# A change to a kernel

A Trainium2 kernel in raw Bass. Each change is traced through the code before it is run; then its result is given, and at the end why.

## The inputs

From the reference program:

~~~python
kernel_name = 'mk_seq_postln_d2_jaxref_r8_54e96c'
~~~

The reference program's inputs, by name, type and shape:

~~~text
L0_attn_x: float32 [2, 512, 512]
L0_attn_Wq_down: float32 [512, 64]
L0_attn_Wq_up: float32 [64, 512]
L0_attn_Wq_rope: float32 [512, 8192]
L0_attn_Wkv_down: float32 [512, 64]
L0_attn_Wk_up: float32 [64, 512]
L0_attn_Wv_up: float32 [64, 512]
L0_attn_Wk_rope: float32 [512, 64]
L0_attn_Wo: float32 [512, 512]
L0_ffn_w1: float32 [1376, 512]
L0_ffn_w3: float32 [1376, 512]
L0_ffn_w2: float32 [512, 1376]
L0_ffn_lora_A1: float32 [16, 512]
L0_ffn_lora_B1: float32 [1376, 16]
L0_ffn_lora_A3: float32 [16, 512]
L0_ffn_lora_B3: float32 [1376, 16]
L0_ffn_lora_A2: float32 [16, 1376]
L0_ffn_lora_B2: float32 [512, 16]
L1_attn_Wq: float32 [512, 4096]
L1_attn_Wk: float32 [512, 1024]
L1_attn_Wv: float32 [512, 1024]
L1_attn_Wo: float32 [4096, 512]
L1_ffn_weight: float32 [512, 512]
L1_ffn_bias: float32 [512]
L1_ffn_centroids: float32 [64, 512]
L1_ffn_assignments: int32 [512]
~~~

## The kernel

This version passes the check below. Parts that the changes do not touch are left out, as marked.

~~~python
import math
from contextlib import ExitStack
import concourse.bass as bass
from concourse import mybir
F32 = mybir.dt.float32
F32R = mybir.dt.float32r
ACT = mybir.ActivationFunctionType
ALU = mybir.AluOpType
AXX = mybir.AxisListType.X
P = 128
T = 1024
NB = 2
S = T // NB
D = 512
DC = D // P
TT = T // P
ST = S // P
# ... lines 18 to 20 left out
ROPE = 64
GH = 4
NG = NH0 // GH
PARTS = 2
CROWS = 3 * HD0
MROW = 96
KC0 = ROPE + HD0
# ... lines 28 to 32 left out
def mla_stage(nc, ctx, dram, sb, groups=NG):
    SCALE = float((HD0 + ROPE) ** -0.5)
    own = ExitStack()
    with own:
        def buf(name, shape, dt=F32):
            return own.enter_context(nc.sbuf_tensor(name, shape, dt))
        def sem(name):
            return ctx.enter_context(nc.semaphore(name))
        w_raw = buf("w_raw", [P, DC, 2, P])
        w_hi = buf("w_hi", [P, DC, 2, P], F32R)
        w_lo = buf("w_lo", [P, DC, 2, P], F32R)
        Q1 = sb["Q1"]
        Q2 = sb["Q2"]
        K1 = sb["K1"]
        K2 = sb["K2"]
        KX = sb["KX"]
        probs = buf("probs", [P, GH, ST, S])
        p_parts = buf("p_parts", [P, 2, GH, PAIRED, S], F16)
        p_hi, p_lo = p_parts[:, 0, :, :, :], p_parts[:, 1, :, :, :]
        w_up = buf("w_up", [P, 2 * D])
        v_rest = buf("v_rest", [P, PAIRED, GH, HD0])
        o_sum = buf("o_sum", [P, ST, GH, HD0])
        row_max = buf("row_max", [P, ST, GH])
        mrow = sb["mrow"]
        oT = buf("oT", [P, S])
        recip = buf("recip", [P, ST, GH, 1])
        V_slot, V_parts, V, O, ident = sb["V_slot"], sb["V_parts"], sb["V"], sb["X"], sb["ident"]
        ps_score = [own.enter_context(nc.psum_tensor(f"ps_score{i}", [P, 2, S], F32)) for i in range(2)]
        ps_max = [own.enter_context(nc.psum_tensor(f"ps_max{i}", [P, S], F32)) for i in range(2)]
        ps_x = own.enter_context(nc.psum_tensor("ps_x", [P, S], F32))
        ps_o = own.enter_context(nc.psum_tensor("ps_o", [P, S], F32))
        w_in = sem("wq_in")
        w_step = sem("wq_step")
# ... lines 66 to 73 left out
        max_taken = sem("max_taken")
        max_turned = sem("max_turned")
        row_made = sem("row_made")
        row_in = sem("row_in")
        scored = sem("scored")
        exped = sem("exped")
        p_high = sem("p_high")
        p_low = sem("p_low")
        v_step = sem("v_step")
        v_in = sem("v_in")
        pv_made = sem("pv_made")
        o_taken = sem("o_taken")
        o_turned = sem("o_turned")
        r_made = sem("r_made")
        o_made = sem("o_made")
        x_in = [sem(f"x_in{c}") for c in range(DC)]
        down_in = sem("w_down_in")
        up_in = sem("w_up_in")
        krope_in = sem("w_krope_in")
        x_split = sem("x_split")
        job_made = sem("job_made")
        job_high = sem("job_high")
# ... lines 96 to 102 stand in the diff
        parts_out = [sem(f"parts_out{m}") for m in range(DC)]
        gate_sp, gate_pool = sb["gate_sp"], sb["gate_pool"]
        jobs = [("c", 0, b) for b in range(NB)]
        jobs += [(k, m, b) for m in range(DC) for k in "qk" for b in range(NB)]
        N_R = len(jobs)
        jobs += [("r", 0, b) for b in range(NB)]
# ... lines 109 to 115 stand in the diff
        halves = probs[:, :, :, :].bitcast(F32R).rearrange("p j t s -> p (j t s)").rearrange(
            "p (r m t) -> p r m t", r=2, m=DC)
        hi = {"q": sb["X"][:, :, :].bitcast(F32R).rearrange("p t n -> p (t n)").rearrange("p (m t) -> p m t", m=DC),
              "k": halves[:, 0, :, :]}
        lo = {"q": Q1[:, :, :, :].rearrange("p b j s -> p (b j s)").rearrange("p (m t) -> p m t", m=DC),
              "k": halves[:, 1, :, :]}
        xT = p_parts[:, :, :, :, :].bitcast(F32).rearrange("p r j t s -> p (r j t s)").rearrange("p (c t) -> p c t", c=DC)
# ... lines 123 to 130 stand in the diff
            "p0 p1 T p2 v3 v2 v1 v0 m00 m01 s00 m02 q0 m03 m10 q1 q2 m11 "
            "m12 s01 m13 s10 m20 s11 m21 s20 m22 o m23 s21 m30 m31 s30 m32 s31 m33")
        ACT_ORDER = step_list(
            "w A x00 h0 t B x01 x10 "
            "x11 h1 x20 x21 h2 x30 h3 x31")
        DVE_ORDER = step_list(
            "a m00 m01 m02 m03 m10 m11 m12 m13 "
            "b m20 m21 m22 m23 m30 m31 o m32 m33")
        tiles = [at[0] for kind, at in PE_ORDER if kind == "v"]
        V_FIRST, V_LAST = tiles[0], tiles[-1]
        FIRST_PAIRED = [t for t in tiles if t < PAIRED][0]
        w_view = dram["w_qrope"].rearrange("(c p) n -> p c n", p=P)
        block = own.enter_context(nc.Block())
        def run(engine, body):
            body(0, True, groups == 1)
            if groups > 2:
                with engine.Fori(1, groups - 1) as g:
                    body(g, False, False)
            if groups > 1:
                body(groups - 1, False, True)
        @block.sync
        def _(sp):
            def load_w(g):
                sp.dma_start(w_raw[:, :, :, :].rearrange("p c a n -> p c (a n)"),
                             w_view[:, :, bass.ds(g * 2 * P, 2 * P)]).then_inc(w_in, 16)
            def rows(tile, src, g, b, row, parts, landed):
                at = ROPE + row * HD0
                sp.dma_start(tile[at:at + parts * HD0, b, :, :].bitcast(F32),
                             dram[src][bass.ds(g * GH, GH), 0:parts * HD0, b * S:(b + 1) * S].rearrange("h r t -> r h t"))\
                  .then_inc(landed, 16)
            def max_keys(g, b):
                rows(KX, "content_k", g, b, 0, 1, max_in[b])
            def content(g, b):
                rows(Q2, "content_q", g, b, 0, 1, max_in[b])
                rows(Q2, "content_q", g, b, 1, 2, content_in[b])
                rows(K2, "content_k", g, b, 0, 2, content_in[b])
                rows(K2, "content_k", g, b, 2, 1, content_in[b])
            def copy_q(n, b):
                sp.wait_ge(q_high, 2 * n + 2)
                sp.dma_start(Q1[0:ROPE, b, :, :].bitcast(F32), Q2[0:ROPE, b, :, :].bitcast(F32)).then_inc(q_copied[b], 16)
            sp.dma_start(w_down, dram["w_down"].rearrange("(c p) n -> p c n", p=P)).then_inc(down_in, 16)
            for c in range(DC):
                sp.dma_start(xT[:, c, :], dram["xT"][c * P:(c + 1) * P, :]).then_inc(x_in[c], 16)
            sp.dma_start(w_up[0:LAT, 0:D], dram["w_qup"]).then_inc(up_in, 16)
            sp.dma_start(w_up[LAT:P, :], dram["w_kvup"]).then_inc(up_in, 16)
            sp.dma_start(w_krope, dram["w_krope"].rearrange("(c p) n -> p c n", p=P)).then_inc(krope_in, 16)
            load_w(0)
            def store(m):
                for i, k in enumerate("qk"):
                    n = NB + 2 * NB * m + NB * i + NB - 1
                    sp.wait_ge(job_high, n + 1)
                    sp.wait_ge(job_low, n + 1 - NB)
                    for r, part in enumerate((hi[k], lo[k])):
# ... lines 184 to 198 stand in the diff
                sp.wait_ge(parts_out[m], 64)
            def body(g, first, last):
                for b in range(NB):
                    n = 2 * g + b
                    sp.wait_ge(row_made, n + 1)
                    sp.dma_start(Q2[MROW:MROW + 1, b, :, :].bitcast(F32), mrow[0:GH, :].bitcast(F32)).then_inc(row_in, 16)
                    if not last:
                        max_keys(g + 1, b)
                    if b == 0 and not last:
                        sp.wait_ge(w_split, 2 * g + 2)
                        sp.sem_inc(gate_sp, 1)
                        load_w(g + 1)
                    if not (last and b == 1):
                        copy_q(n + 1, 1 - b)
                    if not last:
                        sp.wait_ge(scored, 8 * (n + 1))
                        sp.sem_inc(gate_sp, 1)
                        content(g + 1, b)
            run(sp, body)
        @block.gpsimd
        def _(pool):
            def split_w(g, pair):
                if pair == 0:
                    pool.wait_ge(w_in, 16 * (g + 1))
                pool.wait_ge(w_split, 2 * g + pair)
                pool.wait_ge(q_made, 4 * g - 1 + pair)
                pool.sem_inc(gate_pool, 1)
                pool.tensor_copy(w_hi[:, :, pair, :], w_raw[:, :, pair, :]).then_inc(w_step, 1)
                pool.wait_ge(w_step, 2 * g + pair + 1)
                pool.tensor_tensor(w_lo[:, :, pair, :], w_raw[:, :, pair, :], w_hi[:, :, pair, :],
                                   ALU.subtract).then_inc(w_split, 1)
            def values(g, b, n, first):
                if not first:
                    pool.wait_ge(pv_made, n - 1)
                    pool.sem_inc(gate_pool, 1)
                def heads(t, count):
                    return V[:, b * ST + t:b * ST + t + count, bass.ds(g * GH * HD0, GH * HD0)].rearrange(
                        "p t (h d) -> p t h d", h=GH)
# ... lines 237 to 247 left out
                pool.sem_inc(gate_pool, 1)
                pool.tensor_tensor(v_rest[:, :, :, :], v_rest[:, :, :, :], part(V_parts, 1), ALU.subtract).then_inc(v_step, 1)
                pool.wait_ge(v_step, 4 * n + 4)
                pool.sem_inc(gate_pool, 1)
                pool.tensor_copy(part(V_parts, 2), v_rest[:, :, :, :]).then_inc(v_in, 1)
            def low_p(n, j):
                pool.wait_ge(p_high, GH * n + j + 1)
                pool.sem_inc(gate_pool, 1)
                pool.tensor_tensor(p_lo[:, j, :, :], probs[:, j, 0:PAIRED, :], p_hi[:, j, :, :], ALU.subtract)\
                    .then_inc(p_low, 1)
            def body(g, first, last):
                for b in range(NB):
                    n = 2 * g + b
                    if b == 0 and not last:
                        split_w(g + 1, 0)
                    if first and b == 0:
                        pool.wait_ge(job_high, len(jobs))
                        pool.sem_inc(gate_pool, 1)
                    low_p(n, 0)
                    if b == 0 and not last:
                        split_w(g + 1, 1)
# ... lines 269 to 297 stand in the diff
                                   ALU.subtract).then_inc(w_split, 1)
            for b in range(NB):
                pool.wait_ge(rope_low, b + 1)
                pool.tensor_copy(K2[0:ROPE, b, 1:GH, :], K2[0:ROPE, b, 0:1, :].broadcast_to([ROPE, GH - 1, S]))\
                    .then_inc(rope_spread, 1)
            run(pool, body)
        @block.scalar
        def _(act):
            def high(n, b, pair, src=ps_x):
                act.wait_ge(q_made, 2 * n + pair + 1)
                for k in range(2):
                    ins = act.activation(Q2[0:ROPE, b, 2 * pair + k, :], src[k * ROPE:(k + 1) * ROPE, :], ACT.Copy)
                ins.then_inc(q_high, 1)
            def exp(n, j, half):
                act.wait_ge(scored, 8 * n + 2 * j + half + 1)
                act.activation(probs[:, j, 2 * half:2 * half + 2, :], ps_score[half][:, :, :], ACT.Exp,
                               scale=SCALE).then_inc(exped, 1)
            def high_p(n, j):
                act.wait_ge(exped, 8 * n + 2 * j + 1)
                act.activation(p_hi[:, j, :, :], probs[:, j, 0:PAIRED, :], ACT.Copy).then_inc(p_high, 1)
# ... lines 318 to 326 stand in the diff
                if kind == "c":
                    out = cT[:, b * S:(b + 1) * S]
                elif kind == "r":
                    out = K1[:, b, :]
                elif kind == "v":
                    out = V[:, m, :]
                else:
                    out = hi[kind][:, m, b * S:(b + 1) * S]
                act.activation(out, bank(n), ACT.Copy).then_inc(job_high, 1)
                if kind == "r":
# ... lines 337 to 353 stand in the diff
                for b in range(NB):
                    n = 2 * g + b
                    more = not (last and b == 1)
                    before = not (first and b == 0)
# ... lines 358 to 363 stand in the diff
                                act.wait_ge(row_in, 16 * n)
                            act.activation(mrow[0:GH, :], ps_max[0][0:GH, :], ACT.Copy, scale=-1.0,
                                           bias=EXP_SHIFT / SCALE).then_inc(row_made, 1)
                        if kind == "t" and before:
                            take_o(n - 1)
                        if kind == "x":
                            exp(n, at[0], at[1])
                        if kind == "h":
                            high_p(n, at[0])
                        if kind == "B" and more:
                            high(n + 1, 1 - b, 1)
            run(act, body)
            take_o(2 * groups - 1)
        @block.vector
        def _(dve):
            def low(n, b, pair, src=ps_x):
                dve.wait_ge(q_high, 2 * n + pair + 1)
                for k in range(2):
                    ins = dve.tensor_tensor(Q1[ROPE:P, b, 2 * pair + k, :], src[k * ROPE:(k + 1) * ROPE, :],
                                            Q2[0:ROPE, b, 2 * pair + k, :], ALU.subtract)
                ins.then_inc(q_low, 1)
            def take_max(n, j, t):
                dve.wait_ge(max_made, 16 * n + 4 * j + t + 1)
                dve.tensor_reduce(row_max[:, t, j:j + 1], ps_max[t % 2][:, :], axis=AXX, op=ALU.max)\
                   .then_inc(max_taken, 1)
            def normalise(g, b, n):
                dve.wait_ge(o_turned, n + 1)
                outs = ps_x[:, :].rearrange("p (u m) -> p u m", u=ST * GH)
                dve.reciprocal(recip[:, :, :, :].rearrange("p t h a -> p (t h) a"), outs[:, :, VP * HD0:VP * HD0 + 1])\
                   .then_inc(r_made, 1)
                dve.tensor_reduce(o_sum[:, :, :, :].rearrange("p t h d -> p (t h) d"),
                                  outs[:, :, 0:VP * HD0].rearrange("p u (d k) -> p u d k", k=VP), axis=AXX, op=ALU.add)\
                   .then_inc(r_made, 1)
                dve.wait_ge(r_made, 2 * n + 2)
                dve.tensor_tensor(O[:, b * ST:(b + 1) * ST, bass.ds(g * GH * HD0, GH * HD0)].rearrange(
                    "p t (h d) -> p t h d", h=GH), o_sum[:, :, :, :],
                    recip[:, :, :, :].broadcast_to([P, ST, GH, HD0]), ALU.mult).then_inc(o_made, 1)
            def rope_keys(b):
                n = N_R + b
# ... lines 403 to 412 stand in the diff
                dve.wait_ge(x_split, 2 * c + 1)
                dve.tensor_tensor(sb["xl"][:, c, :], xT[:, c, :], sb["xh"][:, c, :], ALU.subtract).then_inc(x_split, 1)
            for n in range(NB, N_R):
                kind, m, b = jobs[n]
                dve.wait_ge(job_high, n + 1)
                dve.tensor_tensor(lo[kind][:, m, b * S:(b + 1) * S], bank(n), hi[kind][:, m, b * S:(b + 1) * S],
                                  ALU.subtract).then_inc(job_low, 1)
            rope_keys(0)
            for pair in range(2):
                dve.wait_ge(parts_out[pair], 64)
                low(0, 0, pair, (ps_x, ps_o)[pair])
# ... lines 424 to 431 stand in the diff
                for b in range(NB):
                    n = 2 * g + b
                    more = not (last and b == 1)
                    for kind, at in DVE_ORDER:
                        if kind == "a" and more:
                            low(n + 1, 1 - b, 0)
                        if kind == "m" and more:
                            take_max(n + 1, at[0], at[1])
                        if kind == "b" and more:
                            low(n + 1, 1 - b, 1)
                        if kind == "o" and not (first and b == 0):
                            normalise(g - 1 + b, 1 - b, n - 1)
            run(dve, body)
            normalise(groups - 1, 1, 2 * groups - 1)
            dve.wait_ge(o_made, 2 * groups)
        @block.tensor
        def _(pe):
            def queries(g, b, pair, third, out=ps_x):
                if b == 0 and third == 0:
                    pe.wait_ge(w_split, 2 * g + pair + 1)
                w, x = ((w_hi, "xh"), (w_lo, "xh"), (w_hi, "xl"))[third]
                for c in range(DC):
                    last = pe.matmul(out[:, :], w[:, c, pair, :], sb[x][:, c, b * S:(b + 1) * S],
                                     start=third == c == 0, stop=third == 2 and c == DC - 1)
                if third == 2:
                    last.then_inc(q_made, 1)
            def max_scores(g, b, n, j, t, wait_free=True):
# ... lines 459 to 466 left out
                pe.matmul(ps_max[t % 2][:, :], Q2[0:KC0, b, j, t * P:(t + 1) * P], KX[0:KC0, b, j, :],
                          start=True, stop=True).then_inc(max_made, 1)
            def scores(g, n, b, j, half, wait_free=True):
# ... lines 470 to 476 left out
                for k in range(2):
# ... lines 478 to 480 left out
                    last = pe.matmul(ps_score[half][:, k, :], K2[0:MROW + 1, b, j, t * P:(t + 1) * P],
                                     Q2[0:MROW + 1, b, j, :], start=False, stop=True)
                last.then_inc(scored, 1)
            def outputs(n, b, t):
                if t == V_FIRST:
                    pe.wait_ge(exped, 8 * (n + 1))
                    pe.wait_ge(v_in, 2 * n + 2)
                if t >= PAIRED:
                    for j in range(GH):
                        pe.matmul(ps_o[32 * j:32 * (j + 1), :], V_slot[:, b, t - PAIRED, j, :], probs[:, j, t, :],
                                  start=t == V_FIRST, stop=False)
                    return
                if t == FIRST_PAIRED:
                    pe.wait_ge(p_low, GH * (n + 1))
                for part in (p_hi, p_lo):
                    for j in range(GH):
                        last = pe.matmul(ps_o[32 * j:32 * (j + 1), :], V_parts[:, b, t, j, :], part[:, j, t, :],
                                         start=False, stop=t == V_LAST and part is p_lo)
                if t == V_LAST:
                    last.then_inc(pv_made, 1)
            def turn_o(n):
                pe.wait_ge(o_taken, n + 1)
# ... lines 503 to 524 stand in the diff
                                     start=True, stop=True)
                elif kind == "k":
                    last = pe.matmul(out, w_up[LAT:P, m * P:(m + 1) * P], cT[LAT:P, b * S:(b + 1) * S],
                                     start=True, stop=True)
                else:
                    last = pe.matmul(out, cT[LAT:P, m * P:(m + 1) * P], w_up[LAT:P, D:2 * D],
                                     start=True, stop=True)
                last.then_inc(job_made, 1)
            pe.wait_ge(down_in, 16)
            for c in range(DC):
                pe.wait_ge(x_in[c], 16)
                for b in range(NB):
                    last = pe.matmul(bank(b), w_down[:, c, :], xT[:, c, b * S:(b + 1) * S],
                                     start=c == 0, stop=c == DC - 1)
                    if c == DC - 1:
                        last.then_inc(job_made, 1)
            pe.wait_ge(up_in, 32)
            pe.wait_ge(job_high, NB)
            for n in range(NB, N_R):
                job(n)
            job(N_R)
            pe.wait_ge(x_split, 2 * DC)
            for pair in range(2):
                pe.wait_ge(job_high, N_R - 4 + pair + 1)
                pe.wait_ge(job_low, N_R - 4 + pair + 1 - NB)
                for third in range(3):
                    queries(0, 0, pair, third, (ps_x, ps_o)[pair])
# ... lines 552 to 578 stand in the diff
                                else:
                                    pe.wait_ge(o_made, n - 1)
                            queries(g + b, 1 - b, 0, at[0])
                        if kind == "T":
                            pe.wait_ge(max_taken, 16 * (n + 1))
                            for t in range(ST):
                                ins = pe.transpose(ps_max[0][0:GH, t * P:(t + 1) * P], row_max[:, t, :], ident[:, :])
# ... lines 586 to 597 stand in the diff
                            if more:
                                pe.wait_ge(q_low, 2 * n + 4)
                            else:
                                pe.wait_ge(o_made, n - 1)
                            turn_o(n - 1)
                        if kind == "q" and more:
                            if at[0] == 0:
                                pe.wait_ge(q_low, 2 * n + 3)
                            queries(g + b, 1 - b, 1, at[0])
            run(pe, body)
            for t in tiles:
                outputs(2 * groups - 1, 1, t)
            pe.wait_ge(o_made, 2 * groups - 1)
            turn_o(2 * groups - 1)
EPS = 1e-5
HID = 1376
HT = 11
HP = HT * P
RANK = 16
LORA_SCALE = 2.0
NKV = 8
GQ = 4
# ... lines 620 to 622 left out
def merge_heads_stage(nc, ctx, dram, sb, ffn):
    own = ExitStack()
    with own:
        def sem(name):
            return ctx.enter_context(nc.semaphore(name))
        X, ident = sb["X"], sb["ident"]
        x = own.enter_context(nc.sbuf_tensor("x_sb", [P, TT, D], F32))
        wo = own.enter_context(nc.sbuf_tensor("wo0_sb", [P, DC, D], F32))
        oT = own.enter_context(nc.sbuf_tensor("oT0", [P, 2, DC, P], F32))
# ... lines 632 to 654 left out
        def _(pe):
# ... lines 656 to 663 left out
            for t in range(TT):
                if t + 1 < TT:
# ... lines 666 to 669 left out
                for c in range(DC):
                    last = pe.matmul(made[t % 2][:, :], oT[:, t % 2, c, :], wo[:, c, :], start=c == 0, stop=c == DC - 1)
                last.then_inc(y_made, 1)
        @block.scalar
        def _(act):
            for t in range(TT):
# ... lines 676 to 678 left out
                act.activation(oT[:, t % 2, :, :], turned[t % 2][:, :, :], ACT.Copy).then_inc(o_taken, 1)
# ... lines 680 to 685 left out
        def _(dve):
            for t in range(TT):
# ... lines 688 to 695 left out
            dve.wait_ge(counted, TT)
            dve.wait_ge(ffn["lora_low"], 5)
def norm_stage(nc, ctx, name, sb, round, out=None, ahead=None):
    own = ExitStack()
    with own:
        X, ident = sb["X"], sb["ident"]
        stats = sb["stats"]
        moments = own.enter_context(nc.sbuf_tensor(name + "moments", [P, TT, 2], F32))
        dev = own.enter_context(nc.sbuf_tensor(name + "dev", [P, TT], F32))
# ... lines 705 to 707 left out
        if not round:
            for s in ("eps_set", "mean_var", "rooted", "inverse", "normed", "x_turned", "high", "low"):
                sb["norm_" + s] = ctx.enter_context(nc.semaphore("norm_" + s))
# ... lines 711 to 714 left out
        base = round * TT
        block = own.enter_context(nc.Block())
        @block.vector
        def _(dve):
            dve.memset(eps[:, :], EPS).then_inc(eps_set, 1)
            for t in range(TT):
# ... lines 721 to 724 left out
            for t in range(TT):
                dve.tensor_scalar(X[:, t, :], X[:, t, :], moments[:, t, 0:1], dev[:, t:t + 1],
                                  ALU.subtract, ALU.mult).then_inc(normed, 1)
            if out is None:
                for t in range(TT):
# ... lines 730 to 732 left out
                dve.wait_ge(low, base + TT)
        @block.scalar
        def _(act):
            act.wait_ge(eps_set, round + 1)
            act.activation(unused[:, :], eps[:, :], ACT.Sqrt)
            act.wait_ge(mean_var, base + TT)
            act.activation(dev[:, :], moments[:, :, 1], ACT.Sqrt, bias=eps[:, 0:1]).then_inc(rooted, 1)
            if out is None:
                for t in range(TT):
                    act.wait_ge(x_turned, base + t + 1)
                    act.activation(sb["xh"][:, :, t * P:(t + 1) * P], turned[t % 4][:, :, :], ACT.Copy)\
                       .then_inc(high, 1)
        @block.tensor
        def _(pe):
            if out is None:
                for t in range(TT):
# ... lines 749 to 755 left out
        def _(sp):
            if ahead is not None:
                ahead(sp)
            if out is not None:
                rows = out.rearrange("(t p) n -> p t n", p=P)
                for t in range(TT):
                    sp.wait_ge(normed, base + t + 1)
                    sp.dma_start(rows[:, t, :], X[:, t, :]).then_inc(stored, 16)
                sp.wait_ge(stored, 16 * TT)
# ... lines 765 to 769 left out
def swiglu_memory(nc, own, ctx):
# ... lines 771 to 773 left out
    def sem(name):
        m[name] = ctx.enter_context(nc.semaphore("ffn_" + name))
    buf("raw", [P, RAW, W13 + D])
    buf("w_hi", [P, RING, 2, DC, P], F32R)
# ... lines 778 to 800 left out
def swiglu_lora_high(act, m):
    act.wait_ge(m["lora_in"], 64)
    act.activation(m["a_hi"][:, :, :], m["a_raw"][:, :, :], ACT.Copy).then_inc(m["lora_high"], 1)
    act.activation(m["b2"][:, :], m["b2_raw"][:, :], ACT.Copy).then_inc(m["lora_high"], 1)
    act.activation(m["a2"][:, :], m["a2_raw"][:, :], ACT.Copy).then_inc(m["lora_high"], 1)
    for i in range(2):
        act.activation(m["b"][:, i, :], m["b_raw"][:, i, :], ACT.Copy).then_inc(m["lora_high"], 1)
def swiglu_lora_low(dve, m, part):
# ... lines 809 to 812 left out
    elif part == 1:
        out, raw, high = m["b2"][rows[1], :], m["b2_raw"][rows[1], :], m["b2"][rows[1], :]
    elif part == 2:
# ... lines 816 to 820 left out
def swiglu_w_high(act, m, s):
    act.wait_ge(m["raw_in"][s % RAW], 16 * (s // RAW + 1))
    act.activation(m["w_hi"][:, s % RING, :, :, :].rearrange("p i c n -> p (i c n)"), m["raw"][:, s % RAW, 0:W13],
                   ACT.Copy).then_inc(m["w_high"], 1)
def swiglu_w_low(pool, m, s):
    pool.wait_ge(m["w_high"], s + 1)
    pool.tensor_tensor(m["w_lo"][:, s % RING, :, :, :].rearrange("p i c n -> p (i c n)"), m["raw"][:, s % RAW, 0:W13],
                       m["w_hi"][:, s % RING, :, :, :].rearrange("p i c n -> p (i c n)"), ALU.subtract)\
        .then_inc(m["w_low"], 1)
AHEAD = 2
def swiglu_stage(nc, ctx, dram, sb, mem):
    own = ExitStack()
    with own:
        def buf(name, shape, dt=F32):
            return own.enter_context(nc.sbuf_tensor("ffn_" + name, shape, dt))
        def sem(name):
            return ctx.enter_context(nc.semaphore("ffn_" + name))
        X, xh, xl = sb["X"], sb["xh"], sb["xl"]
        w_hi, w_lo, raw = mem["w_hi"], mem["w_lo"], mem["raw"]
# ... lines 840 to 883 left out
        def _(act):
            for s, (half, m) in enumerate(STEPS):
                if m == 0:
                    act.wait_ge(u_made, half + 1)
                    act.activation(u[:, :], ps_u[0:SLOTS, :], ACT.Copy, scale=LORA_SCALE).then_inc(u_high, 1)
# ... lines 889 to 891 left out
                act.activation(w2_hi[:, s % RING, :], raw[:, s % RAW, W13:W13 + D], ACT.Copy).then_inc(w2_high, 1)
# ... lines 893 to 903 left out
                act.activation(g_hi[:, s % 2, :], g[:, s % 2, :], ACT.Copy).then_inc(g_high, 1)
        @block.vector
        def _(dve):
# ... lines 907 to 944 left out
            dve.wait_ge(counted, TT)
        @block.tensor
        def _(pe):
# ... lines 948 to 964 left out
            def project(s, half, m):
                pe.wait_ge(w_low, s + 1)
                w = (w_hi, w_lo)
# ... lines 968 to 1023 left out
def gqa_stage(nc, ctx, dram, sb, mem):
    own = ExitStack()
    with own:
        def buf(name, shape, dt=F32):
            return own.enter_context(nc.sbuf_tensor(name, shape, dt))
        def psum(name, shape):
            return own.enter_context(nc.psum_tensor(name, shape, F32))
        def sem(name):
            return ctx.enter_context(nc.semaphore("gqa_" + name))
# ... lines 1033 to 1040 left out
        V = buf("v1", [P, NB, ST, P])
# ... lines 1042 to 1045 left out
        O = [buf(f"o_{k}", [P, NB, GQ, S], F32R) for k in ("hi", "lo")]
# ... lines 1047 to 1085 left out
        first_splits = [([w[:, i] for w in parts], raw[:, i], count)
                        for i in range(2) for parts, raw, count in ((wkv, wkv_raw, wkv_split), (wq, wq_raw, wq_split))]
# ... lines 1088 to 1116 left out
        def _(pool):
# ... lines 1118 to 1125 left out
            def split(parts, raw, count, at_step):
                pool.sem_inc(gate_pool, 1)
                hi, lo = parts
# ... lines 1129 to 1138 left out
            def rope(n, at, parts):
                pool.wait_ge(summed, n + 1)
                pool.sem_inc(gate_pool, 1)
                pool.tensor_copy(parts[0], roped[:, at, :]).then_inc(r_high, 1)
                pool.wait_ge(r_high, n + 1)
                pool.tensor_tensor(parts[1], roped[:, at, :], parts[0], ALU.subtract).then_inc(r_low, 1)
# ... lines 1145 to 1154 left out
            def body(kv, last):
# ... lines 1156 to 1159 left out
                for u in range(2, NU):
# ... lines 1161 to 1168 left out
                    kind, h = after[u]
                    if kind == "o" or not last:
                        n += 1
                        {"o": split_o, "kv": split_kv, "q": split_q}[kind](h, s + n)
# ... lines 1173 to 1183 left out
        def _(act):
            def values(kv, b):
                act.wait_ge(made, START + PER * kv + b + 1)
                act.activation(probsT[:, b, :], ps_r[(START + b) % 2][:, :], ACT.Copy).then_inc(v_taken, 1)
            def turned_values(kv, b):
                act.wait_ge(v_turned, NB * kv + b + 1)
                act.activation(V[:, b, :, :], ps_t[b][:, :].rearrange("p (t n) -> p t n", t=ST), ACT.Copy)\
# ... lines 1191 to 1198 left out
            def take_turned(kv, u, k):
                act.wait_ge(turned, 3 * (NU * kv + u) + k + 1)
                n = S if k < 2 else 2 * P
                act.activation(probsT[:, k, 0:n], ps_t[(u + k) % 2][:, 0:n], ACT.Copy).then_inc(t_taken, 1)
            def take_outputs(kv, u):
                i = NU * kv + u
                act.wait_ge(pv_made, i + 1)
                act.activation(O[0][:, u % 2, u // 2, :], ps_o[:, :], ACT.Copy).then_inc(o_high, 1)
            act.sem_inc(exped, ONE)
            act.wait_ge(wqkv_in, 32)
            for parts, raw, _ in first_splits:
                act.activation(parts[0], raw, ACT.Copy).then_inc(step, 1)
# ... lines 1211 to 1228 left out
        def _(dve):
            def rope(n, ring, bank, keys, take, at, first=False, second=False):
                dve.wait_ge(made, ring + 1)
                if not first:
                    dve.wait_ge(summed, n)
                if not first and not second:
# ... lines 1235 to 1270 left out
            def body(kv, last):
# ... lines 1272 to 1299 left out
                for j in range(2, TT):
                    add_out(j)
            run(dve, body)
            dve.wait_ge(counted, TT)
        @block.tensor
        def _(pe):
# ... lines 1306 to 1343 left out
            def outputs(i, u):
                b = u % 2
                pe.wait_ge(o_low, ONE + i)
                for k, piece in enumerate(pieces):
                    pe.wait_ge(t_taken, 3 * i + k + 1)
                    for tile, at in piece:
                        last = pe.matmul(ps_o[:, tile * P:S], V[:, b, tile, :], probsT[:, k, at:at + S - tile * P],
# ... lines 1351 to 1372 left out
            def body(kv, last):
# ... lines 1374 to 1391 left out
                for u in range(1, NU):
# ... lines 1393 to 1399 left out
                    elif not last:
# ... lines 1401 to 1419 left out
                for j in range(ST, TT):
                    merge(last, tk, j)
            run(pe, body)
def cluster_memory(nc, own, ctx):
# ... lines 1424 to 1427 left out
    for name in ("cent_in", "w_in", "small_in"):
        m[name] = ctx.enter_context(nc.semaphore("cl_" + name))
    return m
def cluster_loads(sp, dram, m):
    sp.dma_start(m["cent"][:, :, :], dram["centroids"].rearrange("(c p) n -> p c n", p=P)).then_inc(m["cent_in"], 16)
    sp.dma_start(m["w_dense"][:, :, :], dram["w_dense"].rearrange("(c p) n -> p c n", p=P)).then_inc(m["w_in"], 16)
    sp.dma_start(m["assign_i"][:, :], dram["assignments"].partition_broadcast(NCL)).then_inc(m["small_in"], 16)
    sp.dma_start(m["bias_sb"][:, :], dram["bias"].rearrange("(a n) -> a n", a=1)).then_inc(m["small_in"], 16)
def cluster_stage(nc, ctx, sb, mem):
    own = ExitStack()
    with own:
        def buf(name, shape, dt=F32):
            return own.enter_context(nc.sbuf_tensor(name, shape, dt))
        def sem(name):
            return ctx.enter_context(nc.semaphore("cl_" + name))
# ... lines 1443 to 1448 left out
        ones = buf("ones_sb", [P, P])
# ... lines 1450 to 1457 left out
        soft = buf("soft", [P, TT, NCL])
        top = buf("top", [P, TT, 1])
        total = buf("total", [P, TT, 1])
        query = buf("query", [P, TT])
# ... lines 1462 to 1464 left out
        ps_l = own.enter_context(nc.psum_tensor("ps_l", [P, TT, NCL], F32))
# ... lines 1466 to 1468 left out
        cent_in, w_in, small_in = mem["cent_in"], mem["w_in"], mem["small_in"]
# ... lines 1470 to 1490 left out
        def _(pool):
            pool.memset(ones[:, :], 1.0).then_inc(ones_set, 1)
# ... lines 1493 to 1495 left out
        def _(act):
            act.wait_ge(w_in, 16)
            act.activation(wh[:, :, :], w[:, :, :], ACT.Copy).then_inc(w_done, 1)
            for b in range(NB):
                act.wait_ge(turnable, b + 1)
                act.activation(logits_T[:, b, :], (ps_c, ps_h)[b][0:NCL, :], ACT.Copy).then_inc(turn_taken, 1)
# ... lines 1502 to 1504 left out
        def _(dve):
# ... lines 1506 to 1520 left out
            dve.tensor_copy(ones_r[:, :], ones[0:1, :]).then_inc(bias_done, 1)
            dve.wait_ge(logits, 1)
            after(dve.tensor_reduce(top[:, :, 0], ps_l[:, :, :], axis=AXX, op=ALU.max))
            dve.tensor_tensor(soft[:, :, :], ps_l[:, :, :], top[:, :, :].broadcast_to([P, TT, NCL]),
# ... lines 1525 to 1528 left out
            after(dve.tensor_tensor(soft[:, :, :], soft[:, :, :], total[:, :, :].broadcast_to([P, TT, NCL]), ALU.mult))
# ... lines 1530 to 1540 left out
            for t in range(TT):
# ... lines 1542 to 1548 left out
            dve.wait_ge(stats_made, TT)
        @block.tensor
        def _(pe):
# ... lines 1552 to 1585 left out
            pe.matmul(ps_c[0:NCL, 0:1], any_hit[:, :], ones[:, 0:1], start=True, stop=True).then_inc(counted, 1)
            dense_tile(2)
            pe.wait_ge(onehot_done, 1)
            pe.matmul(ps_h[:, :], ones[0:NCL, :], onehot[:, :], start=True, stop=True).then_inc(column_made, 1)
            for t in range(3, TT):
                dense_tile(t)
def program(nc, dram, out):
    for name in ("content_q", "content_k"):
        dram[name] = nc.dram_tensor(name, (NH0, PARTS * HD0, T), F32, kind="Internal").ap()
    with ExitStack() as ctx:
        def keep(stack, name, shape, dt=F32):
            sb[name] = stack.enter_context(nc.sbuf_tensor(name, shape, dt))
        sb = {name: ctx.enter_context(nc.semaphore(name)) for name in ("gate_sp", "gate_pool")}
        keep(ctx, "ident", [P, P])
        keep(ctx, "X", [P, TT, D])
        keep(ctx, "xh", [P, DC, T], F32R)
        keep(ctx, "xl", [P, DC, T], F32R)
        keep(ctx, "stats", [P, TT, 6])
        with ExitStack() as layer:
            for name in ("Q1", "Q2", "K2", "KX"):
                keep(layer, name, [P, NB, GH, S], F32R)
            keep(layer, "K1", [P, NB, S], F32R)
            keep(layer, "V", [P, TT, D])
            keep(layer, "V_slot", [P, NB, ST - PAIRED, GH, 32])
            keep(layer, "V_parts", [P, NB, PAIRED, GH, 32], BF16)
            keep(layer, "mrow", [GH, S], F32R)
# ... lines 1612 to 1626 left out
def layouts(i):
# ... lines 1628 to 1640 left out
    x = i["L0_attn_x"].reshape(T, D)
    w13 = pad(np.stack([i["L0_ffn_w1"].T, i["L0_ffn_w3"].T]), 2)
# ... lines 1643 to 1647 left out
    return {
        "x": x,
        "xT": x.T,
# ... lines 1651 to 1656 left out
        "w_ffn": np.concatenate([w13.reshape(2, DC, P, HT, P).transpose(3, 2, 0, 1, 4).reshape(HT, P, W13),
                                 pad(i["L0_ffn_w2"].T, 0).reshape(HT, P, D)], 2),
        "lora_a13": np.tile(np.concatenate([i["L0_ffn_lora_A1"], i["L0_ffn_lora_A3"]], 0).T, (1, 3)),
        "lora_b13": np.tile(np.stack([np.pad(i["L0_ffn_lora_B1"].T, ((0, RANK), (0, HP - HID))),
                                      np.pad(i["L0_ffn_lora_B3"].T, ((RANK, 0), (0, HP - HID)))]), (1, 3, 1)),
        "lora_a2": slots(pad(i["L0_ffn_lora_A2"], 1), 0),
        "lora_b2": slots(i["L0_ffn_lora_B2"].T, 0),
# ... lines 1664 to 1667 left out
        "w_dense": i["L1_ffn_weight"].T,
        "bias": i["L1_ffn_bias"],
        "centroids": i["L1_ffn_centroids"].T,
        "assignments": i["L1_ffn_assignments"],
    }
def kernel(**inputs):
# ... lines 1674 to 1678 left out
    dram = {n[3:]: nc.dram_tensor(n, a.shape, mybir.dt.from_np(a.dtype), kind="ExternalInput").ap()
            for n, a in arrays.items()}
    out = nc.dram_tensor("out", (T, D), F32, kind="ExternalOutput").ap()
# ... lines 1682 to 1684 left out
~~~

## The check

Each version is built for the chip and then run in the instruction-level simulator with its race detector on. The run must end, and the outputs must be finite and agree with the reference within bounds. A version can fail by a data race, a semaphore race, a deadlock, NaN or inf, wrong values, a read of memory that it has not written, or a refusal by the build. The simulator fills memory that was never written with NaN and refuses most reads of bytes that still belong to an earlier tile.

## Change 1, to the kernel above

~~~diff
--- before.py
+++ after.py
@@ -96,7 +96,6 @@
         job_low = sem("job_low")
         set_up = sem("set_up")
         zeros_set = sem("zeros_set")
-        rows_set = sem("rows_set")
         rope_set = sem("rope_set")
         rope_low = sem("rope_low")
         rope_spread = sem("rope_spread")
@@ -109,7 +108,7 @@
         N_V = len(jobs)
         jobs += [("v", t, 0) for t in range(TT)]
         def bank(n):
-            k = n % 8 if n < N_R else n % 4
+            k = n % 8 if n < N_R else n - N_R + 2 if n < N_V else (n - N_V) % 3
             if k < 4:
                 return ps_score[k // 2][:, k % 2, :]
             return (ps_max[0], ps_max[1], ps_x, ps_o)[k - 4][:, :]
@@ -123,8 +122,6 @@
         cT = V[:, 6:8, :].rearrange("p t n -> p (t n)")
         w_down = V[:, 5, :].rearrange("p (c n) -> p c n", c=DC)
         w_krope = V[:, 4, :].rearrange("p (c n) -> p c n", c=DC)
-        ones = V[:, 3, :]
-        zeros = oT
         def step_list(text):
             return [(step[0], [int(c) for c in step[1:]]) for step in text.split()]
         PE_ORDER = step_list(
@@ -184,15 +181,13 @@
                         heads = dram["content_" + k][m * 32:(m + 1) * 32, r * HD0:(r + 1) * HD0, :]
                         sp.dma_start(heads, part[:, m, :].bitcast(F32)).then_inc(parts_out[m], 16)
             store(0)
-            store(1)
             sp.wait_ge(parts_out[0], 64)
-            sp.wait_ge(zeros_set, 2)
-            sp.wait_ge(rows_set, 4)
+            sp.wait_ge(zeros_set, 4)
             for b in range(NB):
                 max_keys(0, b)
                 content(0, b)
-            store(2)
-            store(3)
+            for m in range(1, DC):
+                store(m)
             sp.wait_ge(parts_out[1], 64)
             copy_q(0, 0)
             for m in range(2, DC):
@@ -269,29 +264,16 @@
                     values(g, b, n, first)
                     for j in range(1, GH):
                         low_p(n, j)
-            pool.memset(zeros[:, :], 0.0).then_inc(set_up, 1)
-            pool.wait_ge(set_up, 1)
-            pool.memset(ones[MROW:MROW + 1, :], 1.0).then_inc(set_up, 1)
-            pool.wait_ge(set_up, 2)
             for slot in (V_slot, V_parts):
                 pool.memset(slot[:, :, :, :, :], 0.0).then_inc(set_up, 1)
-            pool.wait_ge(set_up, 4)
+            pool.wait_ge(set_up, 2)
             for slot in (V_slot, V_parts):
                 pool.memset(slot[:, :, :, :, VP * HD0:VP * HD0 + 1], 1.0).then_inc(set_up, 1)
             pool.memset(ident[:, :], 0.0).then_inc(set_up, 1)
-            pool.wait_ge(set_up, 7)
+            pool.wait_ge(set_up, 5)
             pool.affine_select(out=ident[:, :], in_=ident[:, :], compare_op=ALU.not_equal, fill=1.0,
                                base=0, pattern=[[-1, P]], channel_multiplier=1).then_inc(set_up, 1)
-            pool.wait_ge(set_up, 8)
-            for tile in (Q2, K2):
-                pool.tensor_copy(tile[ROPE:P, 1, :, :], zeros[ROPE:P, :].rearrange("p (a s) -> p a s", a=1)
-                                 .broadcast_to([ROPE, GH, S])).then_inc(rows_set, 1)
-            pool.wait_ge(rows_set, 2)
-            pool.wait_ge(zeros_set, 2)
-            for b in range(NB):
-                pool.tensor_copy(K2[MROW:MROW + 1, b, :, :], ones[MROW:MROW + 1, :].rearrange("p (a s) -> p a s", a=1)
-                                 .broadcast_to([1, GH, S])).then_inc(rows_set, 1)
-            pool.wait_ge(rows_set, 4)
+            pool.wait_ge(set_up, 6)
             for pair in range(2):
                 pool.wait_ge(w_step, pair + 1)
                 pool.tensor_tensor(w_lo[:, :, pair, :], w_raw[:, :, pair, :], w_hi[:, :, pair, :],
@@ -318,9 +300,6 @@
             def take_o(n):
                 act.wait_ge(pv_made, n + 1)
                 act.activation(oT[:, :], ps_o[:, :], ACT.Copy).then_inc(o_taken, 1)
-            act.wait_ge(w_in, 16)
-            for pair in range(2):
-                act.activation(w_hi[:, :, pair, :], w_raw[:, :, pair, :], ACT.Copy).then_inc(w_step, 1)
             def job(n):
                 kind, m, b = jobs[n]
                 act.wait_ge(job_made, n + 1)
@@ -337,17 +316,17 @@
                     act.wait_ge(job_high, n + 1)
                     for j in range(GH):
                         act.activation(KX[0:ROPE, b, j, :], K1[0:ROPE, b, :], ACT.Copy).then_inc(rope_set, 1)
-            for n in range(N_R):
+            for n in range(N_R // 2):
                 job(n)
-            job(N_R)
+            act.wait_ge(w_in, 16)
+            for pair in range(2):
+                act.activation(w_hi[:, :, pair, :], w_raw[:, :, pair, :], ACT.Copy).then_inc(w_step, 1)
+            for n in range(N_R // 2, N_R + 1):
+                job(n)
             high(0, 0, 0)
             high(0, 0, 1, ps_o)
             job(N_R + 1)
-            for n in range(N_V, N_V + 6):
-                job(n)
-            act.wait_ge(job_made, len(jobs))
-            for n in range(N_V + 6, len(jobs)):
-                job(n)
+            job(N_V)
             for m in range(DC):
                 act.wait_ge(parts_out[m], 64)
             def body(g, first, last):
@@ -358,6 +337,11 @@
                     for kind, at in ACT_ORDER:
                         if kind == "A" and more:
                             high(n + 1, 1 - b, 0)
+                        if kind == "A" and not before:
+                            for t in range(1, TT):
+                                if t == 6:
+                                    act.wait_ge(job_made, len(jobs))
+                                job(N_V + t)
                         if kind == "w":
                             act.wait_ge(max_turned, n + 1)
                             if before:
@@ -403,10 +387,12 @@
                 dve.wait_ge(job_high, n + 1)
                 dve.tensor_tensor(K2[0:ROPE, b, 0, :], bank(n)[0:ROPE, :], K1[0:ROPE, b, :], ALU.subtract)\
                    .then_inc(rope_low, 1)
-            dve.wait_ge(set_up, 1)
-            for tile in (Q2, K2):
-                dve.tensor_copy(tile[ROPE:P, 0, :, :], zeros[ROPE:P, :].rearrange("p (a s) -> p a s", a=1)
-                                .broadcast_to([ROPE, GH, S])).then_inc(zeros_set, 1)
+            for b in range(NB):
+                for tile in (Q2, K2):
+                    dve.memset(tile[ROPE:P, b, :, :].bitcast(F32), 0.0).then_inc(zeros_set, 1)
+            dve.wait_ge(zeros_set, 2 * NB)
+            for b in range(NB):
+                dve.memset(K2[MROW:MROW + 1, b, :, :].bitcast(F32), 1.0).then_inc(zeros_set, 1)
             for c in range(DC):
                 dve.wait_ge(x_in[c], 16)
                 dve.tensor_copy(sb["xh"][:, c, :], xT[:, c, :]).then_inc(x_split, 1)
@@ -424,8 +410,7 @@
                 for j in range(2 * pair, 2 * pair + 2):
                     for t in range(ST):
                         take_max(0, j, t)
-                if pair == 0:
-                    rope_keys(1)
+            rope_keys(1)
             for m in range(2, DC):
                 dve.wait_ge(parts_out[m], 64)
             def body(g, first, last):
@@ -503,22 +488,22 @@
                 for t in range(ST):
                     last = pe.transpose(ps_x[:, t * P:(t + 1) * P], oT[:, t * P:(t + 1) * P], ident[:, :])
                 last.then_inc(o_turned, 1)
-            def job(n, parts=(0, 1)):
+            def job(n, chunks=range(DC)):
                 kind, m, b = jobs[n]
-                if parts[0] == 0 and n >= 8:
-                    before = n - 8 if n < N_V else n - 4
+                if chunks[0] == 0 and n >= 8:
+                    before = n - 8 if n < N_V else N_R - 2 + n - N_V if n < N_V + 3 else n - 3
                     pe.wait_ge(job_high, before + 1)
                     if NB <= before < N_R:
                         pe.wait_ge(job_low, before + 1 - NB)
-                    elif N_R <= before < N_V:
-                        pe.wait_ge(rope_low, before - N_R + 1)
+                    elif before == N_R:
+                        pe.wait_ge(rope_low, 1)
                 out = bank(n)
                 if kind == "r":
-                    if parts[0] == 0:
+                    if chunks[0] == 0:
                         pe.wait_ge(krope_in, 16)
-                    for c in range(2 * parts[0], 2 * parts[-1] + 2):
+                    for c in chunks:
                         last = pe.matmul(out, w_krope[:, c, :], xT[:, c, b * S:(b + 1) * S], start=c == 0, stop=c == DC - 1)
-                    if parts[-1] == 0:
+                    if chunks[-1] != DC - 1:
                         return
                 elif kind == "q":
                     last = pe.matmul(out, w_up[0:LAT, m * P:(m + 1) * P], cT[0:LAT, b * S:(b + 1) * S],
@@ -552,27 +537,23 @@
             pe.wait_ge(rope_set, GH)
             def first_max(k):
                 max_scores(0, 0, 0, k // 4, k % 4, wait_free=k >= 2)
-            first_max(0)
-            first_max(1)
-            job(N_R + 1, (0,))
-            first_max(2)
-            first_max(3)
-            job(N_R + 1, (1,))
-            first_max(4)
-            first_max(5)
-            for t in range(TT):
-                if t < 5:
-                    first_max(6 + 2 * t)
-                    first_max(7 + 2 * t)
-                job(N_V + t)
-            pe.wait_ge(set_up, 8)
+            for pair in range(2 * GH):
+                first_max(2 * pair)
+                first_max(2 * pair + 1)
+                if pair < DC:
+                    job(N_R + 1, (pair,))
+                elif pair < DC + 3:
+                    queries(0, 1, 0, pair - DC)
+                else:
+                    job(N_V)
+            pe.wait_ge(set_up, 6)
             def body(g, first, last):
                 for b in range(NB):
                     n = 2 * g + b
                     more = not (last and b == 1)
                     before = not (first and b == 0)
                     for kind, at in PE_ORDER:
-                        if kind == "p" and more:
+                        if kind == "p" and more and before:
                             if at[0] == 0:
                                 if first:
                                     pe.wait_ge(q_low, 2 * n + 2)
@@ -586,12 +567,17 @@
                             ins.then_inc(max_turned, 1)
                         if kind == "v" and before:
                             outputs(n - 1, 1 - b, at[0])
+                        if kind == "T" and not before:
+                            for v in range(1, TT):
+                                job(N_V + v)
+                            pe.wait_ge(rope_set, NB * GH)
+                        if kind == "s" and not before and at == [0, 0]:
+                            pe.wait_ge(job_high, len(jobs))
+                            pe.wait_ge(rope_low, NB)
+                        if kind == "s" and first and at == [0, 0]:
+                            pe.wait_ge(rope_spread, b + 1)
                         if kind == "s":
                             scores(g, n, b, at[0], at[1], wait_free=before or at[0] > 0)
-                        if first and b == 0 and (kind, at) == ("m", [0, 0]):
-                            pe.wait_ge(job_high, len(jobs))
-                            pe.wait_ge(rope_set, NB * GH)
-                            pe.wait_ge(rope_spread, NB)
                         if kind == "m" and more:
                             max_scores(g + b, 1 - b, n + 1, at[0], at[1])
                         if kind == "o" and before:
~~~

### Trace

1. Hunks in order.
- `rows_set` is removed.
- `bank`: "r" jobs go to k = 2, 3 and "v" jobs to k = 0, 1, 2 in rotation, all in `ps_score`.
- The `ones` and `zeros` views are removed.
- SP: `store(1)` moves after the first loads; waits `zeros_set` 4; the `rows_set` wait goes.
- Pool: the row fills go; `set_up` is recounted 2, 5, 6; the waits on `rows_set` and `zeros_set` go.
- ACT: the `w_hi` copies move to after job 8; only `job(N_V)` stays in the prologue; the other "v" jobs run at step "A" of n = 0.
- DVE: memsets write `Q2`, `K2` through `.bitcast(F32)` and count on `zeros_set`; `rope_keys(1)` moves after both pairs.
- PE: `job` takes chunks and has a new `before`; the prologue gains `queries(0, 1, 0, ·)` into `ps_x`; "p" is skipped at n = 0; "v" jobs follow "T"; the `rope_set` wait moves to "T" and the other waits to "s".

2. Constants: NB = 2, DC = 4, TT = 8, GH = 4. N_R = 2 + 16 = 18, N_V = 20, len(jobs) = 28. MROW = 96, ROPE = 64.

3. `zeros_set`. DVE issues four zero memsets (b0 Q2, b0 K2, b1 Q2, b1 K2), counting 1 to 4. It waits for 4, then issues two ones memsets on `K2[96:97, b]`, counting 5 and 6. The zero-to-one overwrite is closed by `dve.wait_ge(zeros_set, 2 * NB)`. Only DVE increments, so 4 means the four zero fills.

4. Does SP's wait for 4 instead of 6 race with the ones? `rows` writes from partition `ROPE + row * HD0`. The definition of HD0 is left out. `store` maps partitions onto `dram[...][m * 32:(m + 1) * 32]`, so 128 partitions are 32 heads and HD0 = 4, with NH0 = 128 from DC = 4 slices. K2 content then fills rows 64:72 and 72:76, which stop short of row 96. The DMAs and the ones touch different partitions, and the zeros beneath the DMAs are complete at 4.

5. Who orders the ones before `scores` reads `K2[0:MROW + 1, b]`? No engine waits `zeros_set` 6. PE waits `rope_low` NB at "s00", and `rope_low` is raised by later DVE instructions. In between, DVE passes the `x_split` and `job_high` waits and issues many instructions. The Trainium skill's page "PSUM — Partial Sum Buffer" states that the VectorE queue is strict FIFO, and dozens of DVE instructions separate the memsets from `rope_keys`. PE also waits on `x_split` 2·DC, raised by DVE work behind the memsets. The order holds through those later DVE increments.

6. Are the memsets legal? Their partitions start at 64 (64 rows) and 96 (one row), both quadrant starts, on SBUF. The old code copied F32 `zeros` into the F32R tile, so the output dtype was F32R. The new code writes `tile[...].bitcast(F32)`, and F32R matmuls read those rows: `K2[0:MROW + 1]`, `Q2[0:MROW + 1]`, and zero rows 76 to 95 in particular. Every other printed compute write into an F32R matmul operand (`w_hi`, `Q2[0:ROPE]`, `hi`, `lo` among them) has F32R output; only DMAs use the F32 view. The detour through `zeros` and `ones` in the passing code suggests a rounding requirement on producers. The Trainium skill does not say whether the build refuses this, so the point stays open as a risk.

7. Banks, job by job. Jobs 16 and 17 use k = 0, 1; jobs 10 and 11 last used k = 2, 3. Job 18 uses k = 2 with `before` = 10; job 19 uses k = 3 with `before` = 11. Each waits `job_high` and `job_low` for that job. Job 20 uses k = 0 with `before` = 16, and job 21 k = 1 with 17, both waiting high and low. Job 22 uses k = 2 with `before` = 18 = N_R: `job_high` 19 and `rope_low` 1. Jobs 23 to 27 use k = 0, 1, 2, 0, 1 with `before` = n − 3, waiting `job_high`. Each prior reader is covered. Bank 3 is not reused until the scores.

8. Job 19 in single chunks: only `chunks[0] == 0` waits; `start=c == 0`; the return is skipped at c = 3, so `job_made` rises once, to 20. The interleaved matmuls write `ps_max`, other banks, so the group's written-bits survive.

9. `queries(0, 1, 0, third)` into `ps_x` in the prologue, with no wait of its own since b = 1. The old "p0" waited `q_low` 2. Readers of the earlier content are ACT `high(0, 0, 0)` and DVE `low(0, 0, 0)`. Before pair = 4, PE has issued `first_max(8)` and `first_max(9)` with `wait_free` true. The wait lines of `max_scores` are left out. `ps_max[t % 2]` reuse needs `take_max` of k − 2, which for k = 9 is k = 7. On DVE `low(0, 0, 0)` precedes `take_max` 0 to 7 and itself waits `q_high` 1. The `max_taken` wait therefore covers both readers. `q_made` keeps its order: 1, 2, then 3 for this query.

10. Deadlock check. ACT order: jobs 0 to 8, `w_in` wait, copies, jobs 9 to 18, `high` twice, job 19, job 20. `load_w(0)` is issued by SP with no wait. Pool's `w_lo` needs `w_step` 1, 2 and gives `w_split`, needed by PE only after job 18. `first_max(0)` needs `max_in[0]`, issued after `parts_out[0]` 64 and `zeros_set` 4, and neither depends on it. DVE waits `parts_out[1]` before `low(0, 0, 1)`; `store(1)` needs `job_high` up to 10, reached early. SP's `store(3)` needs job 17, and `copy_q(0, 0)` needs `q_high` 2; both are met by ACT and DVE without PE's later work.

11. Body n = 0. PE: "T" waits `max_taken` 16, transposes, then jobs 21 to 27. ACT: "w" waits `max_turned` 1, "A" does `high(1, 1, 0)` with `q_made` 3, then jobs 21 to 27. PE job 23 needs `job_high` 21, given in ACT's prologue; job 24 needs 22, given at "A", which needs the transpose, `q_made` 3 and PE's job 21, all ahead of job 24 on PE. No cycle forms. `rope_keys(1)` needs `job_high` 20, given after PE pair 3.

12. V aliases. `cT` is `V[:, 6:8]`; ACT waits `job_made` 28 before writing t = 6. `w_krope` (`V[:, 4]`) and `w_down` (`V[:, 5]`) are overwritten by jobs 24 and 25, after PE matmuls later than their readers; the page "TensorE: Matmul & The Clock Gate" states that matmuls finish in program order.

13. Moved waits. "m00" of n = 0 reads `KX[0:ROPE, 1]` after `rope_set` 8 at "T". It reuses `ps_max[0]` after ACT reads `mrow`: job 24's wait for `job_high` 22 follows "w" on ACT. "s00" writes banks 0 and 1 after `job_high` 28; "s01" writes banks 2 and 3 after `rope_low` 2. `rope_spread` b + 1 covers `K2[0:ROPE, b, 1:GH]`. `set_up` counts 2 + 2 + 1 + 1 = 6, matching PE's wait.

14. Weighing. Counts, banks and orders close on printed lines, save the left-out wait of `max_scores` in step 9. The riskiest synchronised access is the prologue query into `ps_x`, closed by the free-bank wait of `first_max(9)`; next comes the ones row, ordered through `pe.wait_ge(rope_low, NB)`. The open point is step 6, a build refusal for F32 memsets feeding F32R matmuls, which would come before any run. It departs from every other compute write shown, and the forecast is that the build refuses it, with a pass as the close alternative.

Verdict before the run: the build refuses it (chance of passing: 42 in 100).

### Result

The version passed the check. It also gave the right result on a Trainium2 chip.

## Why change 1 passed

A near version failed with a data race:

~~~text
PsumBankConflict: PSUM bank conflict (core 0): Activation READ(ps_score0) and the earlier PE WRITE(ps_score0) both use PSUM bank 0, partitions 0-31, and nothing orders them: the earlier instruction is PE instruction #100 and engine Activation is only synchronized with PE instructions through #96.
Prior Instruction I-1474 :  PE Matmult out=[dt.float32@ps_score0_set:[[1024, 128], [1, 512]]] in=[dt.float32r@Q2_set:[[4096, 97], [1, 512]], dt.float32r@K2_set:[[4096, 97], [1, 128]]] start_tensor_calc=False stop_tensor_calc=True tile_size=(128, 128) tile_position=(0, 0) 
[cut]
~~~

From that version to this one:

~~~diff
--- before.py
+++ after.py
@@ -568,6 +568,4 @@
                         if kind == "v" and before:
                             outputs(n - 1, 1 - b, at[0])
-                        if kind == "s":
-                            scores(g, n, b, at[0], at[1], wait_free=before or at[0] > 0)
                         if kind == "T" and not before:
                             for v in range(1, TT):
@@ -579,4 +577,6 @@
                         if kind == "s" and first and at == [0, 0]:
                             pe.wait_ge(rope_spread, b + 1)
+                        if kind == "s":
+                            scores(g, n, b, at[0], at[1], wait_free=before or at[0] > 0)
                         if kind == "m" and more:
                             max_scores(g + b, 1 - b, n + 1, at[0], at[1])
~~~

The tightest place is the handover of `ps_score` from the "v" jobs to the first scores. `bank` sends jobs 20 to 27 to k = 0, 1, 2, 0, 1, 2, 0, 1, so jobs 26 and 27 land in the two banks of `ps_score[0]`. At n = 0, "s00" writes those same banks, and it is called with `wait_free=before or at[0] > 0`, which is false there. The guard is `pe.wait_ge(job_high, len(jobs))`: at 28, ACT has finished every job copy. `pe.wait_ge(rope_low, NB)` likewise covers DVE's read of k = 3 by `rope_keys(1)`. Before the change, the same `job_high` wait stood at "m00", ahead of "s00" in `PE_ORDER`.

The near version called `scores` above these waits, so they came one call late. Its message names a PE write, I-1474, with 97-row `Q2` and `K2` operands, which is the `[0:MROW + 1]` matmul of `scores`. The one ACT read of k = 0 left unordered there is the copy of job 26: PE's job 26 waits `job_high` 24, which closes the copies of jobs 20 and 23, and `exp` waits `scored`. That copy is ordered with PE only up to `act.wait_ge(job_made, len(jobs))`.

The rule comes from the Trainium skill's page "PSUM — Partial Sum Buffer": two engines must be kept apart by semaphore on one bank and quadrant. The message reports that unordered pair. The near version on a chip: not run.

The trace in hindsight. Step 13 closed the real risk: "'s00' writes banks 0 and 1 after `job_high` 28". The error is in steps 6 and 14. Step 6 admitted "The Trainium skill does not say whether the build refuses this", yet step 14 forecast "that the build refuses it". A rounding rule for producers was inferred from the old `zeros` and `ones` detour and never checked. The printed code showed no such rule for memsets; the passing `rows` and `mrow` DMAs write these operands through `.bitcast(F32)`, which step 6 noted, but they say nothing of compute writes. Step 6 also counts `hi` and `lo` among the matmul operands, but no printed matmul reads them; `store` sends them to DRAM through `.bitcast(F32)`. The passing version keeps the memsets, built, and was right on the chip.

Corrections: in step 13, ACT writes `mrow` and reads `ps_max[0]`; k = 2 was last used by job 25 and is covered by `job_high` 28, while `rope_low` 2 covers k = 3. Step 14 should have named "s00" as the riskiest access.

To carry over. When prologue jobs move into the first loop trip and borrow PSUM banks that the trip then writes, list each bank's last reader and check that the wait on it is issued before the first matmul into that bank, above all where that call's own wait is switched off.
